# A change to a kernel

A Trainium2 kernel in raw Bass. Each change is traced through the code before it is run; then its result is given, and at the end why.

## The inputs

The reference program's inputs, by name, type and shape:

~~~text
L0_attn_x: float32 [1, 2048, 128]
L0_attn_Wk: float32 [128, 128]
L0_attn_Wv: float32 [128, 128]
L0_attn_Wr: float32 [128, 128]
L0_attn_Wo: float32 [128, 128]
L0_attn_time_decay: float32 [128]
L0_attn_time_first: float32 [128]
L0_attn_mix_k: float32 [1, 1, 128]
L0_attn_mix_v: float32 [1, 1, 128]
L0_attn_mix_r: float32 [1, 1, 128]
L0_ffn_router_w: float32 [128, 8]
L0_ffn_w1: float32 [8, 128, 512]
L0_ffn_b1: float32 [8, 512]
L0_ffn_w2: float32 [8, 128, 512]
L0_ffn_b2: float32 [8, 512]
L0_ffn_w3: float32 [8, 512, 128]
L0_ffn_b3: float32 [8, 128]
~~~

## The kernel

This version passes the check below. Parts that the changes do not touch are left out, as marked.

~~~python
import concourse.bass as bass
from concourse import mybir
from contextlib import ExitStack
def rwkv_time_mix_then_routed_moe(
    nc: bass.Bass,
    x_d: bass.AP,
    wkT_d: bass.AP,
    wvT_d: bass.AP,
    wrT_d: bass.AP,
    woT_d: bass.AP,
    cols_d: bass.AP,
    router_d: bass.AP,
    wexp_d: bass.AP,
    b1_d: bass.AP,
    b2_d: bass.AP,
    b3_d: bass.AP,
    out_d: bass.AP,
):
    f32, f32r, i32 = mybir.dt.float32, mybir.dt.float32r, mybir.dt.int32
    ALU = mybir.AluOpType
    ACT = mybir.ActivationFunctionType
    AXX = mybir.AxisListType.X
    P = 128
    T, C = x_d.shape
    E = router_d.shape[1]
    F = b1_d.shape[1]
    K = 2
    NT = T // P
    CT = 4
    CW = CT * P
    NC = T // CW
    NF = F // P
    WE = 3 * F
    NS = K * T // P + E - 1
    NSP = NS + NS % 2
    KN = K * NT
    EPS = 1e-5
    NEG = -1e38
    NB3 = E * C // P
    SKIP = 2 * K * T
    xn2_d = nc.dram_tensor("xn2_rows", (T, C), f32, kind="Internal").ap()
    z_d = nc.dram_tensor("expert_rows", (K * T, C), f32, kind="Internal").ap()
    bias_d = nc.dram_tensor("bias_rows", (3, 2, E * F), f32, kind="Internal").ap()
    with ExitStack() as ctx:
        def sb(name, shape, dt=f32):
            return ctx.enter_context(nc.sbuf_tensor(name, shape, dt))
        def sem(name):
            return ctx.enter_context(nc.semaphore(name))
        ident = sb("ident", [P, P])
        ones = sb("ones", [P, P])
        before = sb("before", [P, P])
        iota_f = sb("iota_f", [P, P])
        pair_id = sb("pair_id", [P, KN])
        sel_tmp = sb("sel_tmp", [P, P])
        sel = [sb(f"sel{i}", [P, P], f32r) for i in range(3)]
        cols = sb("cols", [C, 5])
        omix = sb("omix", [C, 3])
        wdec = sb("wdec", [C, 1])
        wdec_row = sb("wdec_row", [C, CW])
        wT = sb("wT", [C, 4, C])
        wcur = sb("wcur", [C, 3, C])
        wprev = sb("wprev", [C, 3, C])
        router = sb("router", [C, E])
        w_raw = sb("w_raw", [P, 2, WE])
        w_hi = sb("w_hi", [P, E * WE], f32r)
        w_lo = sb("w_lo", [P, E * WE], f32r)
        b_raw = sb("b_raw", [P, 3, E * F // P])
        b_hi = sb("b_hi", [P, 3, E * F // P], f32r)
        b_lo = sb("b_lo", [P, 3, E * F // P], f32r)
        xs = sb("xs", [P, NT, C])
        stats = sb("stats", [P, 2 * NT, 6])
        mv = sb("mv", [P, 2 * NT, 2])
        vare = sb("vare", [P, 2 * NT])
        lnv = sb("lnv", [P, 2 * NT])
        rstd0 = sb("rstd0", [P, 2 * NT])
        nwt = sb("nwt", [P, 2 * NT])
        rstd = sb("rstd", [P, 2 * NT])
        lg = sb("lg", [P, NT, E])
        gates = sb("gates", [P, K, NT])
        te_i = sb("te_i", [1, NSP], i32)
        tb_i = sb("tb_i", [1, NSP], i32)
        t3_i = sb("t3_i", [1, NSP], i32)
        gat_i = sb("gat_i", [P, NSP], i32)
        sca_i = sb("sca_i", [P, NSP], i32)
        gat_now = sb("gat_now", [P, 2], i32)
        sca_now = sb("sca_now", [P, 2], i32)
        psum = [ctx.enter_context(nc.psum_tensor(f"bank{i}", [P, 512], f32)) for i in range(8)]
        consts_ready = sem("consts_ready")
        pool_step = sem("pool_step")
        cols_in, proj_in, router_in, bias_in = sem("cols_in"), sem("proj_in"), sem("router_in"), sem("bias_in")
        x_in = [sem(f"x_in{c}") for c in range(NC)]
        wdec_exp, mix_ready, wscaled = sem("wdec_exp"), sem("mix_ready"), sem("wscaled")
        w_in = [sem("w_in0"), sem("w_in1")]
        whi_ready, wlo_ready = sem("whi_ready"), sem("wlo_ready")
        bhi_ready, blo_ready, bias_out, bias_back, bias_zero, bias_pad = (
            sem("bhi_ready"), sem("blo_ready"), sem("bias_out"), sem("bias_back"), sem("bias_zero"), sem("bias_pad"))
        stats_ready, aggr_ready, vare_ready, lnv_ready, rstd0_ready, newton, rstd_ready = (
# ... lines 98 to 118 left out
        gat_ready, sca_ready, pool_passed = sem("gat_ready"), sem("sca_ready"), sem("pool_passed")
        idx_ready, offs_ready = sem("idx_ready"), sem("offs_ready")
        rows_in = [sem("rows_in0"), sem("rows_in1")]
        rowsT_psum, xh_ready, xl_ready = sem("rowsT_psum"), sem("xh_ready"), sem("xl_ready")
        h1_psum, h2_psum, silu_ready, hid_ready = sem("h1_psum"), sem("h2_psum"), sem("silu_ready"), sem("hid_ready")
        hidT_psum, hh_ready, hl_ready = sem("hidT_psum"), sem("hh_ready"), sem("hl_ready")
        y_psum, y_ready = sem("y_psum"), sem("y_ready")
# ... lines 126 to 128 left out
        def sp(name, shape, dt=f32):
            return phase.enter_context(nc.sbuf_tensor(name, shape, dt))
# ... lines 131 to 146 left out
        phase = late
        bias = sp("bias", [P, E * F], f32r)
        with ExitStack() as phase:
            onehot = sp("onehot", [P, KN, P], f32r)
            hi_oh = sp("hi_oh", [P, KN, NSP])
            hi_id = sp("hi_id", [P, KN, NSP], f32r)
            pr = sp("pr", [P, NT, E])
            cand = sp("cand", [P, NT, E])
# ... lines 155 to 158 left out
            keep = sp("keep", [P, E, NT])
            incl = sp("incl", [P, E, NT])
            pos = sp("pos", [P, E, NT])
            tcount = sp("tcount", [P, E, NT])
            ntile = sp("ntile", [P, E])
            tend = sp("tend", [P, E])
            tbase = sp("tbase", [P, E])
            red = sp("red", [P, NT])
            slot = sp("slot", [P, KN])
            slot_i = sp("slot_i", [P, KN], i32)
            lo_i = sp("lo_i", [P, KN], i32)
            hi_i = sp("hi_i", [P, KN], i32)
            lo_f = sp("lo_f", [P, KN])
            hi_f = sp("hi_f", [P, KN])
            te_c = sp("te_c", [1, NSP, E - 1])
            te_f = sp("te_f", [1, 4, NSP])
            idx_f = sp("idx_f", [P, NSP])
            idx_z = sp("idx_z", [P, NSP])
            idx_t = sp("idx_t", [P, NSP], i32)
        with ExitStack() as phase:
            rows = sp("rows", [P, 2, C])
            xh = sp("xh", [C, 2, P], f32r)
            xl = sp("xl", [C, 2, P], f32r)
            silu = sp("silu", [P, 2, F])
            hid = sp("hid", [P, 2, F])
            hh = sp("hh", [P, 2, F], f32r)
            hl = sp("hl", [P, 2, F], f32r)
            yrow = sp("yrow", [P, 2, C])
            zrow = sp("zrow", [P, K, NT, C])
        block = ctx.enter_context(nc.Block())
        ps_T, ps_K, ps_V, ps_R, ps_O, ps_T2, ps_L, ps_X = psum
        pe_rows, pe_y = psum[0], psum[7]
        pe_h1, pe_h2, pe_hT = psum[1:3], psum[3:5], psum[5:7]
        def tiles(buf, c):
            return buf[:, c * CT:(c + 1) * CT]
        @block.sync
        def _(sp):
            sp.dma_start(cols[:], cols_d).then_inc(cols_in, 16)
            for c in range(NC):
                sp.dma_start(tiles(xs, c), x_d.rearrange("(n p) c -> p n c", p=P)[:, c * CT:(c + 1) * CT])\
                  .then_inc(x_in[c], 16)
                if c == 0:
                    for i, w in enumerate((wkT_d, wvT_d, wrT_d, woT_d)):
                        sp.dma_start(wT[:, i], w).then_inc(proj_in, 16)
            sp.dma_start(router[:], router_d).then_inc(router_in, 16)
            sp.dma_start(b_raw[:, 0], b1_d.rearrange("e (q f) -> (e q) f", q=P // E)).then_inc(bias_in, 16)
            sp.dma_start(b_raw[:, 1], b2_d.rearrange("e (q f) -> (e q) f", q=P // E)).then_inc(bias_in, 16)
            sp.dma_start(b_raw[:, 2, 0:NB3], b3_d.rearrange("e (q h) -> (e q) h", q=P // E))\
              .then_inc(bias_in, 16)
            for e in range(E):
                if e >= 2:
                    sp.wait_ge(wlo_ready, e - 1)
                sp.dma_start(w_raw[:, e % 2], wexp_d[:, e]).then_inc(w_in[e % 2], 16)
                if e == 1:
                    sp.wait_ge(bhi_ready, 1)
                    sp.wait_ge(blo_ready, 1)
                    for h, b in enumerate((b_hi, b_lo)):
                        part = b[:].bitcast(f32)
                        sp.dma_start(bias_d[0:2, h].rearrange("b (p f) -> p b f", p=P), part[:, 0:2]).then_inc(bias_out, 16)
                        sp.dma_start(bias_d[2, h, 0:E * C].rearrange("(p f) -> p f", p=P), part[:, 2, 0:NB3])\
                          .then_inc(bias_out, 16)
                        sp.dma_start(bias_d[2, h, E * C:].rearrange("(p f) -> p f", p=P), part[:, 2, NB3:])\
                          .then_inc(bias_out, 16)
            for c in range(NC):
                sp.wait_ge(xn2_ready, CT * (c + 1))
                sp.dma_start(xn2_d.rearrange("(n p) c -> p n c", p=P)[:, c * CT:(c + 1) * CT], xn2[:, c % 2])\
                  .then_inc(xn2_out[c], 16)
            sp.wait_ge(bias_out, 96)
            sp.wait_ge(bias_zero, 1)
            sp.dma_start(bias[0:6, :].bitcast(f32), bias_d.rearrange("b h f -> (b h) f"))\
              .then_inc(bias_back, 16)
            sp.wait_ge(y_out[0], 16 * ((NS + 1) // 2))
            sp.wait_ge(y_out[1], 16 * (NS // 2))
            for c in range(NC):
                for k in range(K):
                    sp.dma_start(zrow[:, k, c * CT:(c + 1) * CT],
                                 z_d[k * T + c * CW:k * T + (c + 1) * CW].rearrange("(n p) c -> p n c", p=P))\
                      .then_inc(z_in[c], 16)
            for c in range(NC):
                sp.wait_ge(out_ready, c + 1)
                sp.dma_start(out_d.rearrange("(n p) c -> p n c", p=P)[:, c * CT:(c + 1) * CT], tiles(xs, c))\
                  .then_inc(out_stored, 16)
            sp.wait_ge(out_stored, 16 * NC)
        @block.gpsimd
        def _(pool):
# ... lines 244 to 251 left out
            g.iota(iota_f[:], pattern=[[1, P]], base=0, channel_multiplier=0,
                   allow_small_or_imprecise_dtypes=True).then_inc(pool_step, 1)
            g.iota(pair_id[:], pattern=[[P, KN]], base=1, channel_multiplier=1,
                   allow_small_or_imprecise_dtypes=True).then_inc(pool_step, 1)
            pool.wait_ge(pool_step, 6)
            g.memset(xnT[:, 0:1], 0.0).then_inc(xnT_pad, 1)
# ... lines 258 to 261 left out
            for i in range(3):
# ... lines 263 to 265 left out
                pool.wait_ge(pool_step, n)
                g.affine_select(out=sel[i][:], in_=sel_tmp[:], compare_op=ALU.is_ge, fill=0.0, base=2 * i + 1,
                                pattern=[[0, P]], channel_multiplier=-1).then_inc(pool_step, 1)
                n += 1
                pool.wait_ge(pool_step, n)
            g.engine_nop().then_inc(consts_ready, 1)
            pool.wait_ge(bhi_ready, 1)
            g.tensor_tensor(b_lo[:], b_raw[:], b_hi[:].bitcast(f32), ALU.subtract).then_inc(blo_ready, 1)
            for i in range(NC + 2):
                c = i
                if c < NC:
                    pool.wait_ge(rstd_ready, 1 + 2 * max(c - 2, 0) + min(c, 2))
                    if c >= 2:
                        pool.wait_ge(xnT_psum, c - 1)
                    for t in range(c * CT, (c + 1) * CT):
                        g.tensor_scalar(xn[:, c % 2, t % CT], xs[:, t], mv[:, t, 0:1], rstd[:, t:t + 1],
                                        ALU.subtract, ALU.mult).then_inc(xn_ready, 1)
                c = i - 1
                if 0 <= c < NC:
                    t0 = c * CW
                    pool.wait_ge(m_ready, c + 1)
                    pool.wait_ge(k_ready, c + 1)
                    if c:
                        pool.wait_ge(den_ready, c)
                    g.tensor_tensor(eb[:], kk[:, c % 2], mst[:, 1 + t0:1 + t0 + CW], ALU.subtract)\
                     .then_inc(b_ready, 1)
                    for e in range(2 * c, 2 * c + 2):
                        pool.wait_ge(whi_ready, e + 1)
                        g.tensor_tensor(w_lo[:, e * WE:(e + 1) * WE], w_raw[:, e % 2],
                                        w_hi[:, e * WE:(e + 1) * WE].bitcast(f32), ALU.subtract)\
                         .then_inc(wlo_ready, 1)
            pool.wait_ge(rwkv_ready, NC)
            g.memset(bias[:].bitcast(f32), 0.0).then_inc(bias_zero, 1)
            def gather(j, p, waits=True):
                if waits:
                    pool.wait_ge(rowsT_psum, j - 1)
                    pool.sem_inc(pool_passed, 1)
                g.tensor_copy(gat_now[:, p:p + 1], gat_i[:, bass.ds(j, 1)]).then_inc(gat_ready, 1)
                pool.wait_ge(gat_ready, j + 1)
                pool.sem_inc(pool_passed, 1)
                g.indirect_dma_start(
                    out=rows[:, p], out_offset=None, in_=xn2_d,
                    in_offset=bass.IndirectOffsetOnAxis(ap=gat_now[:, p:p + 1], axis=0))\
                 .then_inc(rows_in[p], 16)
            def scatter(j, p):
                pool.wait_ge(y_ready, j + 1)
                pool.sem_inc(pool_passed, 1)
                g.tensor_copy(sca_now[:, p:p + 1], sca_i[:, bass.ds(j, 1)]).then_inc(sca_ready, 1)
                pool.wait_ge(sca_ready, j + 1)
                pool.sem_inc(pool_passed, 1)
                g.indirect_dma_start(
                    out=z_d, out_offset=bass.IndirectOffsetOnAxis(ap=sca_now[:, p:p + 1], axis=0),
                    in_=yrow[:, p], in_offset=None, bounds_check=K * T - 1, oob_is_err=False)\
                 .then_inc(y_out[p], 16)
            pool.wait_ge(idx_ready, 4)
            for c in range(NC):
                pool.wait_ge(xn2_out[c], 16)
            LAG = 5
# ... lines 324 to 333 left out
        def _(act):
# ... lines 335 to 339 left out
            act.wait_ge(bias_pad, 1)
            a.activation(b_hi[:], b_raw[:], ACT.Copy).then_inc(bhi_ready, 1)
            def inverse_root_guess(c, n):
                act.wait_ge(vare_ready, n)
                a.activation(lnv[:, c * CT:(c + 1) * CT], vare[:, c * CT:(c + 1) * CT], ACT.Ln)\
                 .then_inc(lnv_ready, 1)
                act.wait_ge(lnv_ready, n)
                a.activation(rstd0[:, c * CT:(c + 1) * CT], lnv[:, c * CT:(c + 1) * CT], ACT.Exp, scale=-0.5)\
                 .then_inc(rstd0_ready, 1)
            n_ln = 0
            for i in range(NC + 2):
                c = i
                if c < NC:
                    n_ln += 1
                    inverse_root_guess(c, n_ln)
                    act.wait_ge(xnT_psum, c + 1)
                    a.activation(xnT[:, 1 + c * CW:1 + (c + 1) * CW], ps_T[:], ACT.Copy).then_inc(xnT_ready, 1)
                    act.wait_ge(k_psum, c + 1)
                    if c >= 2:
                        act.wait_ge(rwkv_ready, c - 1)
                    a.activation(kk[:, c % 2], ps_K[:], ACT.Copy).then_inc(k_ready, 1)
                    act.wait_ge(v_psum, c + 1)
                    a.activation(vv[:, c % 2], ps_V[:], ACT.Copy).then_inc(v_ready, 1)
                    act.wait_ge(r_psum, c + 1)
                    if c:
# ... lines 365 to 368 left out
                    act.wait_ge(expr, c + 1)
                    act.wait_ge(consts_ready, 1)
                    a.activation(rtmp[:], rtmp[:], ACT.Ln, bias=ones[:, 0:1]).then_inc(lnsig, 1)
                c = i - 1
                if 0 <= c < NC:
                    act.wait_ge(a_ready, c + 1)
                    a.activation(ea[:], ea[:], ACT.Exp).then_inc(ea_ready, 1)
                    act.wait_ge(b_ready, c + 1)
                    a.activation(eb[:], eb[:], ACT.Exp).then_inc(eb_ready, 1)
                    act.wait_ge(dmin_ready, c + 1)
                    a.activation(e2[:], e2[:], ACT.Exp).then_inc(e2_ready, 1)
                    act.wait_ge(dmax_ready, c + 1)
                    a.activation(e1[:], e1[:], ACT.Exp, scale=-1.0).then_inc(e1_ready, 1)
                    for e in range(2 * c, 2 * c + 2):
                        act.wait_ge(w_in[e % 2], 16 * (e // 2 + 1))
                        a.activation(w_hi[:, e * WE:(e + 1) * WE], w_raw[:, e % 2], ACT.Copy)\
                         .then_inc(whi_ready, 1)
                    act.wait_ge(q_ready, c + 1)
                    a.activation(q1[:], q1[:], ACT.Ln).then_inc(lnq_ready, 1)
                    act.wait_ge(scale_log, c + 1)
                    a.activation(q1[:], q1[:], ACT.Exp, scale=-1.0).then_inc(scale_ready, 1)
                c = i - 2
                if 0 <= c:
                    n_ln += 1
                    inverse_root_guess(NC + c, n_ln)
                    act.wait_ge(xn2T_psum, c + 1)
                    if c:
                        act.wait_ge(logits_psum, c)
                    a.activation(xn2T[:], ps_T2[:], ACT.Copy).then_inc(xn2T_ready, 1)
            act.wait_ge(route, 2)
            a.activation(pr[:], pr[:], ACT.Exp).then_inc(exp_ready, 1)
            act.preload_act_table_set("silu_and_others")
            def x_hi(j, p, first=False):
                act.wait_ge(rowsT_psum, j + 1)
                if not first:
                    act.wait_ge(h2_psum, j - 1)
                a.activation(xh[:, p], pe_rows[:, 0:P], ACT.Copy).then_inc(xh_ready, 1)
            def silu_of(j, p, first=False):
                act.wait_ge(h1_psum, j + 1)
                if not first:
                    act.wait_ge(hid_ready, j - 1)
                a.activation(silu[:, p], pe_h1[p][:], ACT.Silu).then_inc(silu_ready, 1)
            def hid_hi(j, p, first=False):
                act.wait_ge(hidT_psum, j + 1)
                if not first:
                    act.wait_ge(y_psum, j - 1)
                a.activation(hh[:, p], pe_hT[p][:], ACT.Copy).then_inc(hh_ready, 1)
            x_hi(0, 0, first=True)
            x_hi(1, 1, first=True)
            silu_of(0, 0, first=True)
            x_hi(2, 0)
            silu_of(1, 1, first=True)
            hid_hi(0, 0, first=True)
            x_hi(3, 1)
            silu_of(2, 0)
            hid_hi(1, 1, first=True)
            with act.Fori(0, (NS - 5) // 2) as jj:
                for s in range(2):
# ... lines 427 to 436 left out
        def _(dve):
            v = nc.vector
            counts = {}
            def root(c, n):
                s = slice(c * CT, (c + 1) * CT)
                for t in range(c * CT, (c + 1) * CT):
# ... lines 443 to 446 left out
                dve.wait_ge(aggr_ready, CT * n)
                v.tensor_scalar(vare[:, s], mv[:, s, 1], EPS, None, ALU.add).then_inc(vare_ready, 1)
                dve.wait_ge(rstd0_ready, n)
                v.tensor_tensor(nwt[:, s], rstd0[:, s], rstd0[:, s], ALU.mult).then_inc(newton, 1)
                dve.wait_ge(newton, 3 * n - 2)
                v.tensor_tensor(nwt[:, s], nwt[:, s], vare[:, s], ALU.mult).then_inc(newton, 1)
                dve.wait_ge(newton, 3 * n - 1)
                v.tensor_scalar(nwt[:, s], nwt[:, s], -0.5, 1.5, ALU.mult, ALU.add).then_inc(newton, 1)
                dve.wait_ge(newton, 3 * n)
                v.tensor_tensor(rstd[:, s], rstd0[:, s], nwt[:, s], ALU.mult).then_inc(rstd_ready, 1)
            dve.wait_ge(cols_in, 16)
            v.tensor_scalar(omix[:], cols[:, 2:5], -1.0, 1.0, ALU.mult, ALU.add).then_inc(mix_ready, 1)
            dve.wait_ge(wdec_exp, 1)
            v.tensor_scalar(wdec[:], wdec[:], -1.0, None, ALU.mult).then_inc(mix_ready, 1)
            v.memset(wdec_row[:], 0.0).then_inc(mix_ready, 1)
            dve.wait_ge(mix_ready, 3)
            v.tensor_scalar(wdec_row[:], wdec_row[:], wdec[:, 0:1], None, ALU.add).then_inc(mix_ready, 1)
            dve.wait_ge(proj_in, 64)
            for i in range(3):
                v.tensor_scalar(wcur[:, i], wT[:, i], cols[:, 2 + i:3 + i], None, ALU.mult).then_inc(wscaled, 1)
                v.tensor_scalar(wprev[:, i], wT[:, i], omix[:, i:i + 1], None, ALU.mult).then_inc(wscaled, 1)
            v.memset(b_raw[:, 2, NB3:], 0.0).then_inc(bias_pad, 1)
            n_ln = 0
            for i in range(NC + 2):
# ... lines 471 to 481 left out
                if 0 <= c < NC:
# ... lines 483 to 496 left out
                    dve.wait_ge(d_ready, c + 1)
                    v.tensor_scalar(e2[:], dd[:], 0.0, None, ALU.min).then_inc(dmin_ready, 1)
                    v.tensor_scalar(e1[:], dd[:], 0.0, None, ALU.max).then_inc(dmax_ready, 1)
                    dve.wait_ge(eb_ready, c + 1)
                    dve.wait_ge(v_ready, c + 1)
# ... lines 502 to 513 left out
                    dve.wait_ge(q1_ready, c + 1)
                    v.tensor_tensor(q1[:], q1[:], e2[:], ALU.add).then_inc(q_ready, 1)
                    dve.wait_ge(num_ready, c + 1)
                    v.tensor_tensor(n1[:], e1[:], num[:, prev], ALU.mult).then_inc(n1_ready, 1)
                    dve.wait_ge(n2_ready, c + 1)
                    dve.wait_ge(n1_ready, c + 1)
                    v.tensor_tensor(n1[:], n1[:], dd[:], ALU.add).then_inc(n_ready, 1)
                    dve.wait_ge(lnq_ready, c + 1)
                    dve.wait_ge(logsig_ready, c + 1)
                    v.tensor_tensor(q1[:], q1[:], logsig[:, c % 2], ALU.subtract).then_inc(scale_log, 1)
                    dve.wait_ge(scale_ready, c + 1)
                    dve.wait_ge(n_ready, c + 1)
# ... lines 526 to 529 left out
                if 0 <= c:
# ... lines 531 to 540 left out
                    for t in range(c * CT, (c + 1) * CT):
                        v.tensor_scalar(xn2[:, c % 2, t % CT], xs[:, t], mv[:, NT + t, 0:1],
                                        rstd[:, NT + t:NT + t + 1], ALU.subtract, ALU.mult).then_inc(xn2_ready, 1)
                    dve.wait_ge(logits_psum, c + 1)
                    v.tensor_copy(lg[:, c * CT:(c + 1) * CT],
                                  ps_L[:, c * CT * E:(c + 1) * CT * E].rearrange("p (t e) -> p t e", e=E))\
                     .then_inc(logits_ready, 1)
            n = [0]
            def step(ins):
                n[0] += 1
                ins.then_inc(route, 1)
                dve.wait_ge(route, n[0])
            def over_e(t):
                return t.unsqueeze(2).broadcast_to([P, NT, E])
            dve.wait_ge(logits_ready, NC)
# ... lines 556 to 565 left out
            for k in range(K):
# ... lines 567 to 571 left out
                if k == 0:
                    step(v.scalar_tensor_tensor(pr[:], oh[0][:], -2.0, pr[:], ALU.mult, ALU.add))
            v.tensor_tensor(mask[:], oh[0][:].rearrange("p n e -> p e n"), oh[1][:].rearrange("p n e -> p e n"),
                            ALU.add).then_inc(mask_ready, 1)
            dve.wait_ge(rank_psum, 1)
            flat = "p e n -> p (e n)"
            step(v.tensor_copy(tot[:].rearrange(flat), ps_X[:, 0:E * NT]))
            step(v.tensor_tensor_scan(incl[:].rearrange(flat), keep[:].rearrange(flat), tot[:].rearrange(flat),
                                      0.0, ALU.mult, ALU.add))
            step(v.tensor_tensor(pos[:], incl[:], tot[:], ALU.subtract))
            step(v.tensor_tensor(pos[:].rearrange(flat), ps_T2[:, 0:E * NT], pos[:].rearrange(flat), ALU.add))
            step(v.tensor_scalar(tcount[:], iota_f[:, 0:NT].unsqueeze(1).broadcast_to([P, E, NT]), float(P), None,
                                 ALU.mult))
            step(v.tensor_tensor(tcount[:], incl[:, :, NT - 1:NT].broadcast_to([P, E, NT]), tcount[:], ALU.is_gt))
            step(v.tensor_reduce(ntile[:], tcount[:], AXX, ALU.add))
            step(v.tensor_tensor_scan(tend[:], ones[:, 0:E], ntile[:], 0.0, ALU.mult, ALU.add))
            step(v.tensor_tensor(tbase[:], tend[:], ntile[:], ALU.subtract))
            step(v.scalar_tensor_tensor(pos[:], tbase[:].unsqueeze(2).broadcast_to([P, E, NT]), float(P), pos[:],
                                        ALU.mult, ALU.add))
            for k in range(K):
                step(v.tensor_tensor(cand[:], oh[k][:], pos[:].rearrange("p e n -> p n e"), ALU.mult))
                step(v.tensor_reduce(slot[:, k * NT:(k + 1) * NT], cand[:], AXX, ALU.add))
            step(v.tensor_copy(slot_i[:], slot[:]))
            step(v.tensor_scalar(lo_i[:], slot_i[:], P - 1, None, ALU.bitwise_and))
            step(v.tensor_scalar(hi_i[:], slot_i[:], P.bit_length() - 1, None, ALU.logical_shift_right))
            step(v.tensor_copy(lo_f[:], lo_i[:]))
            step(v.tensor_copy(hi_f[:], hi_i[:]))
            step(v.tensor_tensor(hi_oh[:], iota_f[:, 0:NSP].unsqueeze(1).broadcast_to([P, KN, NSP]),
                                 hi_f[:].unsqueeze(2).broadcast_to([P, KN, NSP]), ALU.is_equal))
            v.tensor_tensor(hi_id[:], hi_oh[:], pair_id[:].unsqueeze(2).broadcast_to([P, KN, NSP]), ALU.mult)\
             .then_inc(onehot_hi, 1)
            for k in range(4):
                s = slice(k * KN // 4, (k + 1) * KN // 4)
                v.tensor_tensor(onehot[:, s], iota_f[:].unsqueeze(1).broadcast_to([P, KN // 4, P]),
                                lo_f[:, s].unsqueeze(2).broadcast_to([P, KN // 4, P]), ALU.is_equal)\
                 .then_inc(onehot_lo, 1)
            step(v.tensor_tensor(te_c[:], iota_f[0:1, 0:NSP].unsqueeze(2).broadcast_to([1, NSP, E - 1]),
                                 tend[0:1, 0:E - 1].unsqueeze(1).broadcast_to([1, NSP, E - 1]), ALU.is_ge))
            step(v.tensor_reduce(te_f[:, 0], te_c[:], AXX, ALU.add))
            for q, (buf, width) in enumerate(((te_i, WE), (tb_i, F), (t3_i, C))):
                step(v.tensor_scalar(te_f[:, 1 + q], te_f[:, 0], float(width), None, ALU.mult))
                v.tensor_copy(buf[:], te_f[:, 1 + q]).then_inc(offs_ready, 1)
            dve.wait_ge(idx_psum, 1)
            step(v.tensor_scalar(idx_f[:], ps_L[:, 256:256 + NSP], -1.0, None, ALU.add))
            step(v.tensor_scalar(idx_z[:], idx_f[:], 0.0, float(SKIP), ALU.is_lt, ALU.mult))
            step(v.tensor_tensor(idx_z[:], idx_z[:], idx_f[:], ALU.add))
            v.tensor_copy(sca_i[:], idx_z[:]).then_inc(idx_ready, 1)
            step(v.tensor_copy(idx_t[:], idx_f[:]))
            v.tensor_scalar(gat_i[:], idx_t[:], T - 1, None, ALU.bitwise_and).then_inc(idx_ready, 3)
            def x_lo(j, p):
                dve.wait_ge(xh_ready, j + 1)
                v.tensor_tensor(xl[:, p], pe_rows[:, 0:P], xh[:, p].bitcast(f32), ALU.subtract)\
                 .then_inc(xl_ready, 1)
            def hidden(j, p, first=False):
                dve.wait_ge(silu_ready, j + 1)
                dve.wait_ge(h2_psum, j + 1)
                if not first:
                    dve.wait_ge(hidT_psum, j - 1)
                v.tensor_tensor(hid[:, p], silu[:, p], pe_h2[p][:], ALU.mult).then_inc(hid_ready, 1)
            def hid_lo(j, p):
                dve.wait_ge(hh_ready, j + 1)
                v.tensor_tensor(hl[:, p], pe_hT[p][:], hh[:, p].bitcast(f32), ALU.subtract).then_inc(hl_ready, 1)
            def y_copy(j, p, scattered=None):
                dve.wait_ge(y_psum, j + 1)
                if scattered is not None:
                    dve.wait_ge(y_out[p], scattered)
                v.tensor_copy(yrow[:, p], pe_y[:, 0:C]).then_inc(y_ready, 1)
            x_lo(0, 0)
            x_lo(1, 1)
            hidden(0, 0, first=True)
            x_lo(2, 0)
            hidden(1, 1, first=True)
            hid_lo(0, 0)
            x_lo(3, 1)
            hidden(2, 0)
            hid_lo(1, 1)
            y_copy(0, 0)
            x_lo(4, 0)
            hidden(3, 1)
            hid_lo(2, 0)
            y_copy(1, 1)
            with dve.Fori(0, (NS - 7) // 2) as jj:
# ... lines 654 to 666 left out
            for c in range(NC):
                dve.wait_ge(z_in[c], 16 * K)
                for k in range(K):
                    for t in range(c * CT, (c + 1) * CT):
                        last = v.scalar_tensor_tensor(xs[:, t], zrow[:, k, t], gates[:, k, t:t + 1], xs[:, t],
                                                      ALU.mult, ALU.add)
                        last.then_inc(mixed, 1)
                    if k == 0:
                        dve.wait_ge(mixed, 2 * CT * c + CT)
# ... lines 676 to 678 left out
        def _(pe):
            m = nc.tensor
            pe.wait_ge(consts_ready, 1)
            for i in range(NC + 2):
                c = i
                if c < NC:
# ... lines 685 to 687 left out
                    for t in range(CT):
                        last = m.transpose(ps_T[:, t * P:(t + 1) * P], xn[:, c % 2, t], ident[:])
                    last.then_inc(xnT_psum, 1)
                    pe.wait_ge(xnT_ready, c + 1)
                    if c == 0:
                        pe.wait_ge(wscaled, 6)
                        pe.wait_ge(xnT_pad, 1)
                    for w, (bank, done, free) in enumerate(((ps_K, k_psum, k_ready), (ps_V, v_psum, v_ready),
                                                            (ps_R, r_psum, logsig_ready))):
                        if c:
                            pe.wait_ge(free, c)
                        m.matmul(bank[:], wcur[:, w], xnT[:, 1 + c * CW:1 + (c + 1) * CW], start=True, stop=False)
                        m.matmul(bank[:], wprev[:, w], xnT[:, c * CW:(c + 1) * CW], start=False, stop=True)\
                         .then_inc(done, 1)
                c = i - 2
                if 0 <= c:
# ... lines 704 to 706 left out
                    for t in range(CT):
                        last = m.matmul(ps_O[:, t * C:(t + 1) * C], rwkv[:, t * P:(t + 1) * P], wT[:, 3],
                                        start=True, stop=True)
                    last.then_inc(o_psum, 1)
                    pe.wait_ge(xn2_ready, CT * (c + 1))
                    if c:
                        pe.wait_ge(xn2T_ready, c)
                    for t in range(CT):
                        last = m.transpose(ps_T2[:, t * P:(t + 1) * P], xn2[:, c % 2, t], ident[:])
                    last.then_inc(xn2T_psum, 1)
                    pe.wait_ge(xn2T_ready, c + 1)
                    if c == 0:
                        pe.wait_ge(router_in, 16)
                    else:
                        pe.wait_ge(logits_ready, c)
                    for t in range(CT):
                        n = (c * CT + t) * E
                        last = m.matmul(ps_L[:, n:n + E], xn2T[:, t * P:(t + 1) * P], router[:], start=True, stop=True)
                    last.then_inc(logits_psum, 1)
            pe.wait_ge(mask_ready, 1)
            m.matmul(ps_X[:, 0:E * NT], ones[:], mask[:].rearrange("p e n -> p (e n)"), start=True, stop=True)
            m.matmul(ps_T2[:, 0:E * NT], before[:], mask[:].rearrange("p e n -> p (e n)"), start=True, stop=True)\
             .then_inc(rank_psum, 1)
            pe.wait_ge(onehot_hi, 1)
            for kn in range(KN):
                if kn % (KN // 4) == 0:
                    pe.wait_ge(onehot_lo, kn // (KN // 4) + 1)
                last = m.matmul(ps_L[:, 256:256 + NSP], onehot[:, kn], hi_id[:, kn], start=kn == 0, stop=kn == KN - 1)
            last.then_inc(idx_psum, 1)
            def rows_T(j, p, landed, first=False):
                pe.wait_ge(rows_in[p], landed)
                if not first:
                    pe.wait_ge(xl_ready, j)
                m.transpose(pe_rows[:, 0:P], rows[:, p], ident[:]).then_inc(rowsT_psum, 1)
            def up(j, p, first=False):
                e = pe.value_load(te_i[0:1, bass.ds(j, 1)], min_val=0, max_val=(E - 1) * WE)
                b = pe.value_load(tb_i[0:1, bass.ds(j, 1)], min_val=0, max_val=(E - 1) * F)
                pe.wait_ge(xl_ready, j + 1)
                for h, (bank, done, free) in enumerate(((pe_h1, h1_psum, silu_ready), (pe_h2, h2_psum, hid_ready))):
                    if not first:
                        pe.wait_ge(free, j - 1)
                    m.matmul(bank[p][:], sel[h][:], bias[:, bass.ds(b, F)], start=True, stop=False)
                    m.matmul(bank[p][:], xh[:, p], w_hi[:, bass.ds(e + h * F, F)], start=False, stop=False)
                    m.matmul(bank[p][:], xh[:, p], w_lo[:, bass.ds(e + h * F, F)], start=False, stop=False)
                    m.matmul(bank[p][:], xl[:, p], w_hi[:, bass.ds(e + h * F, F)], start=False, stop=True)\
                     .then_inc(done, 1)
            def hid_T(j, p, first=False):
                pe.wait_ge(hid_ready, j + 1)
                if not first:
                    pe.wait_ge(hl_ready, j - 1)
                for f in range(NF):
                    last = m.transpose(pe_hT[p][:, f * P:(f + 1) * P], hid[:, p, f * P:(f + 1) * P], ident[:])
                last.then_inc(hidT_psum, 1)
            def down(j, p, first=False):
                e = pe.value_load(te_i[0:1, bass.ds(j, 1)], min_val=0, max_val=(E - 1) * WE)
                b = pe.value_load(t3_i[0:1, bass.ds(j, 1)], min_val=0, max_val=(E - 1) * C)
                pe.wait_ge(hl_ready, j + 1)
                if not first:
                    pe.wait_ge(y_ready, j)
                m.matmul(pe_y[:, 0:C], sel[2][:], bias[:, bass.ds(b, C)], start=True, stop=False)
                for f in range(NF):
                    part = slice(f * P, (f + 1) * P)
                    at = e + (2 * F + f * C)
                    m.matmul(pe_y[:, 0:C], hh[:, p, part], w_hi[:, bass.ds(at, C)], start=False, stop=False)
                    m.matmul(pe_y[:, 0:C], hh[:, p, part], w_lo[:, bass.ds(at, C)], start=False, stop=False)
                    last = m.matmul(pe_y[:, 0:C], hl[:, p, part], w_hi[:, bass.ds(at, C)], start=False,
                                    stop=f == NF - 1)
                last.then_inc(y_psum, 1)
            pe.wait_ge(offs_ready, 3)
            pe.wait_ge(whi_ready, E)
            pe.wait_ge(wlo_ready, E)
            pe.wait_ge(bias_back, 16)
            rows_T(0, 0, 16, first=True)
            rows_T(1, 1, 16)
            up(0, 0, first=True)
            rows_T(2, 0, 32)
            up(1, 1, first=True)
            hid_T(0, 0, first=True)
            rows_T(3, 1, 32)
            up(2, 0)
            hid_T(1, 1, first=True)
            down(0, 0, first=True)
            rows_T(4, 0, 48)
            up(3, 1)
            hid_T(2, 0)
            down(1, 1)
            with pe.Fori(0, (NS - 5) // 2) as jj:
                for s in range(2):
                    rows_T(2 * jj + (5 + s), (5 + s) % 2, 16 * jj + 48 + 16 * s)
                    up(2 * jj + (4 + s), s)
                    hid_T(2 * jj + (3 + s), (3 + s) % 2)
                    down(2 * jj + (2 + s), s)
            up(NS - 1, (NS - 1) % 2)
            hid_T(NS - 2, (NS - 2) % 2)
            down(NS - 3, (NS - 3) % 2)
            hid_T(NS - 1, (NS - 1) % 2)
            down(NS - 2, (NS - 2) % 2)
            down(NS - 1, (NS - 1) % 2)
def kernel(**inputs):
    import numpy as np
# ... lines 807 to 809 left out
    B, T, C = a["L0_attn_x"].shape
    E, H, F = a["L0_ffn_w1"].shape
    P = 128
# ... lines 813 to 829 left out
    for name, v in laid.items():
        v = np.ascontiguousarray(v)
        arrays[f"in_{name}"] = v
        args.append(nc.dram_tensor(f"in_{name}", v.shape, mybir.dt.from_np(v.dtype), kind="ExternalInput").ap())
    args.append(nc.dram_tensor("out_0", (T, C), mybir.dt.float32, kind="ExternalOutput").ap())
# ... lines 835 to 838 left out
~~~

## The check

Each version is built for the chip and then run in the instruction-level simulator with its race detector on. The run must end, and the outputs must be finite and agree with the reference within bounds. A version can fail by a data race, a semaphore race, a deadlock, NaN or inf, wrong values, a read of memory that it has not written, or a refusal by the build. The simulator fills memory that was never written with NaN and refuses most reads of bytes that still belong to an earlier tile.

## Change 1, to the kernel above

~~~diff
--- before.py
+++ after.py
@@ -62,8 +62,7 @@
         wprev = sb("wprev", [C, 3, C])
         router = sb("router", [C, E])
         w_raw = sb("w_raw", [P, 2, WE])
-        w_hi = sb("w_hi", [P, E * WE], f32r)
-        w_lo = sb("w_lo", [P, E * WE], f32r)
+        w_two = sb("w_two", [P, E * 2 * WE], f32r)
         b_raw = sb("b_raw", [P, 3, E * F // P])
         b_hi = sb("b_hi", [P, 3, E * F // P], f32r)
         b_lo = sb("b_lo", [P, 3, E * F // P], f32r)
@@ -78,8 +77,6 @@
         lg = sb("lg", [P, NT, E])
         gates = sb("gates", [P, K, NT])
         te_i = sb("te_i", [1, NSP], i32)
-        tb_i = sb("tb_i", [1, NSP], i32)
-        t3_i = sb("t3_i", [1, NSP], i32)
         gat_i = sb("gat_i", [P, NSP], i32)
         sca_i = sb("sca_i", [P, NSP], i32)
         gat_now = sb("gat_now", [P, 2], i32)
@@ -171,7 +168,7 @@
             lo_f = sp("lo_f", [P, KN])
             hi_f = sp("hi_f", [P, KN])
             te_c = sp("te_c", [1, NSP, E - 1])
-            te_f = sp("te_f", [1, 4, NSP])
+            te_f = sp("te_f", [1, 1, NSP])
             idx_f = sp("idx_f", [P, NSP])
             idx_z = sp("idx_z", [P, NSP])
             idx_t = sp("idx_t", [P, NSP], i32)
@@ -191,6 +188,15 @@
         pe_h1, pe_h2, pe_hT = psum[1:3], psum[3:5], psum[5:7]
         def tiles(buf, c):
             return buf[:, c * CT:(c + 1) * CT]
+        def raw_blocks(e):
+            raw = w_raw[:, e % 2]
+            return (raw[:, 0:2 * F].rearrange("p (b f) -> p b f", f=F),
+                    raw[:, 2 * F:].rearrange("p (b c) -> p b c", c=C))
+        def split_blocks(e):
+            at = e * 2 * WE
+            up = w_two[:, at:at + 4 * F].rearrange("p (b h f) -> p h b f", h=2, f=F)
+            down = w_two[:, at + 4 * F:at + 2 * WE].rearrange("p (b h c) -> p h b c", h=2, c=C)
+            return (up[:, 0], up[:, 1]), (down[:, 0], down[:, 1])
         @block.sync
         def _(sp):
             sp.dma_start(cols[:], cols_d).then_inc(cols_in, 16)
@@ -291,9 +297,9 @@
                      .then_inc(b_ready, 1)
                     for e in range(2 * c, 2 * c + 2):
                         pool.wait_ge(whi_ready, e + 1)
-                        g.tensor_tensor(w_lo[:, e * WE:(e + 1) * WE], w_raw[:, e % 2],
-                                        w_hi[:, e * WE:(e + 1) * WE].bitcast(f32), ALU.subtract)\
-                         .then_inc(wlo_ready, 1)
+                        for whole, (hi, lo) in zip(raw_blocks(e), split_blocks(e)):
+                            last = g.tensor_tensor(lo, whole, hi.bitcast(f32), ALU.subtract)
+                        last.then_inc(wlo_ready, 1)
             pool.wait_ge(rwkv_ready, NC)
             g.memset(bias[:].bitcast(f32), 0.0).then_inc(bias_zero, 1)
             def gather(j, p, waits=True):
@@ -381,8 +387,9 @@
                     a.activation(e1[:], e1[:], ACT.Exp, scale=-1.0).then_inc(e1_ready, 1)
                     for e in range(2 * c, 2 * c + 2):
                         act.wait_ge(w_in[e % 2], 16 * (e // 2 + 1))
-                        a.activation(w_hi[:, e * WE:(e + 1) * WE], w_raw[:, e % 2], ACT.Copy)\
-                         .then_inc(whi_ready, 1)
+                        for whole, (hi, _) in zip(raw_blocks(e), split_blocks(e)):
+                            last = a.activation(hi, whole, ACT.Copy)
+                        last.then_inc(whi_ready, 1)
                     act.wait_ge(q_ready, c + 1)
                     a.activation(q1[:], q1[:], ACT.Ln).then_inc(lnq_ready, 1)
                     act.wait_ge(scale_log, c + 1)
@@ -608,9 +615,7 @@
             step(v.tensor_tensor(te_c[:], iota_f[0:1, 0:NSP].unsqueeze(2).broadcast_to([1, NSP, E - 1]),
                                  tend[0:1, 0:E - 1].unsqueeze(1).broadcast_to([1, NSP, E - 1]), ALU.is_ge))
             step(v.tensor_reduce(te_f[:, 0], te_c[:], AXX, ALU.add))
-            for q, (buf, width) in enumerate(((te_i, WE), (tb_i, F), (t3_i, C))):
-                step(v.tensor_scalar(te_f[:, 1 + q], te_f[:, 0], float(width), None, ALU.mult))
-                v.tensor_copy(buf[:], te_f[:, 1 + q]).then_inc(offs_ready, 1)
+            v.tensor_copy(te_i[:], te_f[:, 0]).then_inc(offs_ready, 1)
             dve.wait_ge(idx_psum, 1)
             step(v.tensor_scalar(idx_f[:], ps_L[:, 256:256 + NSP], -1.0, None, ALU.add))
             step(v.tensor_scalar(idx_z[:], idx_f[:], 0.0, float(SKIP), ALU.is_lt, ALU.mult))
@@ -635,7 +640,8 @@
                 dve.wait_ge(y_psum, j + 1)
                 if scattered is not None:
                     dve.wait_ge(y_out[p], scattered)
-                v.tensor_copy(yrow[:, p], pe_y[:, 0:C]).then_inc(y_ready, 1)
+                v.tensor_reduce(yrow[:, p], pe_y[:, 0:2 * C].rearrange("p (h c) -> p c h", h=2), AXX, ALU.add)\
+                 .then_inc(y_ready, 1)
             x_lo(0, 0)
             x_lo(1, 1)
             hidden(0, 0, first=True)
@@ -733,22 +739,27 @@
                     pe.wait_ge(onehot_lo, kn // (KN // 4) + 1)
                 last = m.matmul(ps_L[:, 256:256 + NSP], onehot[:, kn], hi_id[:, kn], start=kn == 0, stop=kn == KN - 1)
             last.then_inc(idx_psum, 1)
+            def expert_of(j):
+                _, (e,) = nc.values_load_multi_w_load_instructions(
+                    te_i[0:1, bass.ds(j, 1)], engines=[mybir.EngineType.PE], min_val=0, max_val=E - 1,
+                    skip_runtime_bounds_check_because="it is a count over E - 1 comparisons")
+                return e
             def rows_T(j, p, landed, first=False):
                 pe.wait_ge(rows_in[p], landed)
                 if not first:
                     pe.wait_ge(xl_ready, j)
                 m.transpose(pe_rows[:, 0:P], rows[:, p], ident[:]).then_inc(rowsT_psum, 1)
             def up(j, p, first=False):
-                e = pe.value_load(te_i[0:1, bass.ds(j, 1)], min_val=0, max_val=(E - 1) * WE)
-                b = pe.value_load(tb_i[0:1, bass.ds(j, 1)], min_val=0, max_val=(E - 1) * F)
+                e = expert_of(j)
                 pe.wait_ge(xl_ready, j + 1)
                 for h, (bank, done, free) in enumerate(((pe_h1, h1_psum, silu_ready), (pe_h2, h2_psum, hid_ready))):
                     if not first:
                         pe.wait_ge(free, j - 1)
-                    m.matmul(bank[p][:], sel[h][:], bias[:, bass.ds(b, F)], start=True, stop=False)
-                    m.matmul(bank[p][:], xh[:, p], w_hi[:, bass.ds(e + h * F, F)], start=False, stop=False)
-                    m.matmul(bank[p][:], xh[:, p], w_lo[:, bass.ds(e + h * F, F)], start=False, stop=False)
-                    m.matmul(bank[p][:], xl[:, p], w_hi[:, bass.ds(e + h * F, F)], start=False, stop=True)\
+                    hi, lo = (w_two[:, bass.ds(e * (2 * WE) + (2 * h + i) * F, F)] for i in range(2))
+                    m.matmul(bank[p][:], sel[h][:], bias[:, bass.ds(e * F, F)], start=True, stop=False)
+                    m.matmul(bank[p][:], xh[:, p], hi, start=False, stop=False)
+                    m.matmul(bank[p][:], xh[:, p], lo, start=False, stop=False)
+                    m.matmul(bank[p][:], xl[:, p], hi, start=False, stop=True)\
                      .then_inc(done, 1)
             def hid_T(j, p, first=False):
                 pe.wait_ge(hid_ready, j + 1)
@@ -758,21 +769,18 @@
                     last = m.transpose(pe_hT[p][:, f * P:(f + 1) * P], hid[:, p, f * P:(f + 1) * P], ident[:])
                 last.then_inc(hidT_psum, 1)
             def down(j, p, first=False):
-                e = pe.value_load(te_i[0:1, bass.ds(j, 1)], min_val=0, max_val=(E - 1) * WE)
-                b = pe.value_load(t3_i[0:1, bass.ds(j, 1)], min_val=0, max_val=(E - 1) * C)
+                e = expert_of(j)
                 pe.wait_ge(hl_ready, j + 1)
                 if not first:
                     pe.wait_ge(y_ready, j)
-                m.matmul(pe_y[:, 0:C], sel[2][:], bias[:, bass.ds(b, C)], start=True, stop=False)
                 for f in range(NF):
                     part = slice(f * P, (f + 1) * P)
-                    at = e + (2 * F + f * C)
-                    m.matmul(pe_y[:, 0:C], hh[:, p, part], w_hi[:, bass.ds(at, C)], start=False, stop=False)
-                    m.matmul(pe_y[:, 0:C], hh[:, p, part], w_lo[:, bass.ds(at, C)], start=False, stop=False)
-                    last = m.matmul(pe_y[:, 0:C], hl[:, p, part], w_hi[:, bass.ds(at, C)], start=False,
-                                    stop=f == NF - 1)
+                    at = e * (2 * WE) + (4 * F + 2 * f * C)
+                    m.matmul(pe_y[:, 0:2 * C], hh[:, p, part], w_two[:, bass.ds(at, 2 * C)], start=f == 0, stop=False)
+                    m.matmul(pe_y[:, 0:C], hl[:, p, part], w_two[:, bass.ds(at, C)], start=False, stop=False)
+                last = m.matmul(pe_y[:, 0:C], sel[2][:], bias[:, bass.ds(e * C, C)], start=False, stop=True)
                 last.then_inc(y_psum, 1)
-            pe.wait_ge(offs_ready, 3)
+            pe.wait_ge(offs_ready, 1)
             pe.wait_ge(whi_ready, E)
             pe.wait_ge(wlo_ready, E)
             pe.wait_ge(bias_back, 16)
~~~

### Trace

1. Hunks in the order of the diff.
 - Persistent SBUF: `w_hi` and `w_lo`, each `[P, E * WE]`, become `w_two` `[P, E * 2 * WE]`, all f32r.
 - `tb_i` and `t3_i` are removed; `te_i` stays.
 - Phase SBUF: `te_f` shrinks from `[1, 4, NSP]` to `[1, 1, NSP]`.
 - New helpers `raw_blocks` and `split_blocks` give views of `w_raw` and `w_two`.
 - Pool: two subtractions per expert, with `wlo_ready` on the second.
 - Activation: two copies per expert, with `whi_ready` on the second.
 - Vector: three scaled index buffers become one copy into `te_i`, and `offs_ready` reaches 1.
 - Vector `y_copy`: a copy of C columns of bank 7 becomes a reduce over 2C columns.
 - PE: `expert_of`, new offsets in `up`, and in `down` a 2C-wide matmul with the bias last; `offs_ready` is awaited at 1.

2. Sizes. `bank[p][:]` is 512 wide against a moving operand of F, so F = 512, NF = 4 and WE = 1536. The 128-wide transposes and `2 * F + f * C` filling WE give C = 128. Experts are split in pairs `2 * c, 2 * c + 2`, so E = 2·NC. With E = 8 and T = 2048 from the printed inputs, NT = 16, KN = 32, NS = 39 and NSP = 40. The `w_two` total is E·2·1536·4 bytes, exactly the sum of the two removed tensors. No SBUF growth appears anywhere.

3. Do the views match? For e = 0, `raw[:, 0:2 * F]` gives [128, 2, 512]. `w_two[:, 0:2048]` as `(b h f)` has b = 2, so `up[:, 0]` is [128, 2, 512] with block step 1024. The lower part is `raw[:, 1024:1536]` as [128, 4, 128]. `w_two[:, 2048:3072]` as `(b h c)` has b = 4, so each half is [128, 4, 128] with block step 256. Shapes agree. For e = 7, `at` is 21504 and the end is 24576, the tensor's last column. All steps after dim 0 stay inside a partition's row. Every block of 3072 columns is covered by the four destinations, so no column is left as NaN.

4. Does the single increment cover both activations? `a.activation(hi, whole, ACT.Copy)` runs first for the 2F part and then for the down part; only the second increments `whi_ready`. The Trainium skill, on PSUM, calls the ScalarE queue strict FIFO and says that engine-attached updates fire on completion. It does not state separately that an earlier activation's writes have landed when a later one completes. The elements pass one pipeline in issue order, so the second one's completion follows the first one's. Neither instruction reads what the other writes. The order is well supported though not spelled out, so a small risk remains.

5. The same question for Pool. Both `g.tensor_tensor(lo, whole, hi.bitcast(f32), ALU.subtract)` come after `pool.wait_ge(whi_ready, e + 1)`. The Trainium skill's GPSIMD page says a core starts instruction N+1 when it finishes its share of N, and that completion needs all eight cores with writes drained. So completion of the second requires every core to be through the first. Neither reads the other's output, so the stale read between cores has no place here.

6. `w_raw` reuse: the DMA for e = 2 waits `wlo_ready` ≥ 1, which is Pool's second subtraction of expert 0. That one follows Activation's copies of expert 0 through `whi_ready`. For e = 7 the wait is 6, which is expert 5 in the same slot 1. Each slot is free when refilled.

7. Can Activation and Pool meet inside `w_two`? While Pool writes `lo` of expert 0, Activation may write `hi` of expert 1. The column ranges are 0:3072 and 3072:6144, disjoint even as bounding ranges. Within one expert the blocks interleave, but `whi_ready` orders the two engines. Closed.

8. Index path. `te_f[:, 0]` is written by `step(v.tensor_reduce(...))`, whose wait on `route` precedes `v.tensor_copy(te_i[:], te_f[:, 0])`. That increments `offs_ready` to 1, and PE waits for 1 before its first `expert_of`. The three removed steps shorten `route`, but `step` uses its own count, and the printed Activation wait is `route` ≥ 2, reached earlier. A waiter on `offs_ready` in a left-out line cannot be judged.

9. `te_f` lies in memory shared with the second phase, and its smaller size moves `idx_f`, `idx_z` and `idx_t`. Is a later writer unordered? The first phase opens with `onehot` (16384 bytes) and two tensors of 5120 bytes, 26624 in all. The second phase's buffers before `zrow` total 20480 bytes, so these small ones face `zrow`. Its DMAs wait on all `y_out` increments, which need gathers after `idx_ready` ≥ 4, issued by Vector after the last index read. The shift is harmless.

10. `expert_of`: the count over E − 1 comparisons lies in 0 to 7, matching `max_val=E - 1`. Slot 38 and the slots past the used ones give at most 7. The engine list holds PE only, and `j` in the loop is a PE expression. Whether this builder call accepts a dynamic slice, and how many registers the extra products need, is not shown in the code.

11. `up` offsets: for h = 0 the halves are at e·3072 + 0 and + 512; for h = 1 at + 1024 and + 1536. Step 3 put hi of block b at 1024b and lo at 1024b + 512, so they match. The bias offset e·512 equals the former `tb_i` value. Products and flags are unchanged: start on the bias, stop on the fourth.

12. `down`, f = 0: `at` = e·3072 + 2048, width 256, thus hi block 0 followed by lo block 0. `start=True` clears bank 7's bits and writes columns 0:256. Next `hl` times hi adds to 0:128. At f = 3 `at` is e·3072 + 2816, ending at 3072, inside the expert. The bias from e·128 adds last to 0:128, which equals the former `t3_i` offset. Columns 128:256 collect the four hh·lo products. No second start occurs inside the group.

13. Columns 128:256 never receive `stop=True`. Does their read break? The Trainium skill's PSUM page says `last_mm` has no observable effect and that a synchronised read of a partial sum is allowed. The final matmul closes the group in the same bank. Output of 256 fp32 is 1 KiB, inside one bank.

14. `y_copy` reads `[P, C, 2]` from `pe_y[:, 0:2 * C]`, one PSUM input, and reduces the innermost pair into fp32 `[P, C]` SBUF. The sum is hh·hi + hl·hi + bias + hh·lo, all four former terms. It waits `y_psum` ≥ j + 1; PE's next `down` waits `y_ready` ≥ j + 1. For j = 0, 1 and 38 the bank is never shared at one time. `yrow` reuse still carries the `y_out[p]` wait where given; the loop that passes it is left out and unchanged.

15. Weighing: layout, arithmetic and semaphore counts close. The riskiest new access is PE's read of `w_two` blocks whose first-half writes carry no increment of their own; `last.then_inc(whi_ready, 1)` and `last.then_inc(wlo_ready, 1)`, with PE's waits for E on both, close it. The leftover doubts are the strictness of the detector there and the builder's handling of `expert_of`. The forecast is a pass.

Verdict before the run: it passes the check (chance of passing: 82 in 100).

### Result

The version passed the check.

## Why change 1 passed

A near version was refused by the build:

~~~text
AssertionError: tensor_tensor: in0 and in1 cannot both be in PSUM; an instruction reads at most one non-scalar input from PSUM (copy one to SBUF first)
  line 842, in kernel: rwkv_time_mix_then_routed_moe(nc, *args)
  line 443, in rwkv_time_mix_then_routed_moe: @block.vector
  line 653, in _: y_copy(0, 0)
  line 643, in y_copy: v.tensor_tensor(yrow[:, p], pe_y[:, 0:C], pe_y[:, C:2 * C], ALU.add).then_inc(y_ready, 1)
~~~

From that version to this one:

~~~diff
--- before.py
+++ after.py
@@ -641,5 +641,6 @@
                 if scattered is not None:
                     dve.wait_ge(y_out[p], scattered)
-                v.tensor_tensor(yrow[:, p], pe_y[:, 0:C], pe_y[:, C:2 * C], ALU.add).then_inc(y_ready, 1)
+                v.tensor_reduce(yrow[:, p], pe_y[:, 0:2 * C].rearrange("p (h c) -> p c h", h=2), AXX, ALU.add)\
+                 .then_inc(y_ready, 1)
             x_lo(0, 0)
             x_lo(1, 1)
~~~

The easiest place to break was the new sum of the two halves of bank 7. After the change `down` leaves hh·hi + hl·hi + bias in `pe_y[:, 0:C]` and hh·lo in `pe_y[:, C:2 * C]`, so `y_copy` must add two PSUM ranges.

The near version did that with `v.tensor_tensor(yrow[:, p], pe_y[:, 0:C], pe_y[:, C:2 * C], ALU.add)`. The build refused it: "in0 and in1 cannot both be in PSUM". The rule comes from the message. The PSUM page of the Trainium skill agrees: a VectorE instruction may take at most one tensor input from PSUM, and a second is read as zeros with no error. On a chip the hh·lo term would then likely be lost (not run).

The passing line gives `v.tensor_reduce` one input, `pe_y[:, 0:2 * C].rearrange("p (h c) -> p c h", h=2)`, a [128, 128, 2] view whose innermost step is C, and reduces that pair into fp32 SBUF. It still follows `dve.wait_ge(y_psum, j + 1)`, and `down(j)` still waits `y_ready` ≥ j.

The operand layout holds as well: `split_blocks` puts hi and lo of each block side by side, and `at = e * (2 * WE) + (4 * F + 2 * f * C)` reads exactly that pair.

The trace in hindsight. Step 14 decided it: "one PSUM input", with all four terms summed; steps 12 and 13 support it.

Step 8 holds: three steps are removed, and the printed Activation wait on `route` ≥ 2 is reached before them, though the steps that raise `route` to 2 are in left-out lines.

Step 9 adds up printed shapes; its first sum, 26624 bytes, also rests on E = 8 and T = 2048 from the printed inputs.

The pass settles the doubts about `expert_of` and its registers at build, and the detector's view of the two-part writes in steps 4 and 5. It settles nothing about completion order on the chip.

To carry over. When a change splits a matmul result over two PSUM column ranges that VectorE must add, count the tensor inputs of the adding instruction that come from PSUM: two are refused, while one strided view under a reduce is a single input.
